# A change to a kernel

A Trainium2 kernel in raw Bass. Each change is traced through the code before it is run; then its result is given, and at the end why.

## The inputs

From the reference program:

~~~python
kernel_name = 'mk_metaformer_d1_conv_nchw256_r2_97c587'
~~~

The reference program's inputs, by name, type and shape:

~~~text
x: float32 [8, 128, 32, 32]
L0_conv_wq: float32 [256, 128, 1, 1]
L0_conv_wk: float32 [256, 128, 3, 3]
L0_conv_wv: float32 [256, 128, 3, 3]
L0_conv_mix: float32 [8, 8]
L0_conv_wo: float32 [256, 256, 1, 1]
L0_conv_bo: float32 [256]
L0_ffn_Wr: float32 [128, 8]
L0_ffn_br: float32 [8]
L0_ffn_ln_g: float32 [8, 128]
L0_ffn_ln_b: float32 [8, 128]
L0_ffn_W1: float32 [8, 128, 512]
L0_ffn_b1: float32 [8, 512]
L0_ffn_W2: float32 [8, 512, 128]
L0_ffn_b2: float32 [8, 128]
~~~

## The kernel

This version passes the check below. Parts that the changes do not touch are left out, as marked.

~~~python
import numpy as np
import concourse.bass as bass
from concourse import mybir
from contextlib import ExitStack
B, C, IMG = 8, 128, 32
TOK = IMG * IMG
HEADS, DH = 8, 32
INNER = HEADS * DH
TAPS = 9
PAD = IMG + 2
EXP, HID = 8, 512
SCALE = DH ** -0.5
P = 128
NB = 512
KC = TOK // P
QC = NB // P
UNITS = HEADS * TOK // NB
# ... lines 18 to 30 left out
AHEAD = KC - 2
# ... lines 32 to 36 left out
def wait(eng, sem, count):
    if isinstance(count, int) and count <= 0:
        return
    eng.wait_ge(sem, count)
def build(nc, x, wq, wk, wv, mix, wo, bo, wr, br, ln_g, ln_b, w1, b1, w2, b2,
# ... lines 42 to 54 left out
    with ctx:
        attn = ExitStack()
        def sem(name):
            return ctx.enter_context(nc.semaphore(name))
        def keep(name, shape, dt):
            return ctx.enter_context(nc.sbuf_tensor(name, shape, dt))
        def a_sb(name, shape, dt):
            return attn.enter_context(nc.sbuf_tensor(name, shape, dt))
        PVT = ctx.enter_context(nc.psum_tensor("PVT", [P, 2 * NB], f32))
        PV = [PVT[:, i * NB:(i + 1) * NB] for i in range(2)]
        ST = [ctx.enter_context(nc.psum_tensor(f"ST{i}", [P, NB], f32)) for i in range(2)]
# ... lines 66 to 71 stand in the diff
        ones_row = keep("ones_row", [1, P], f32)
        vec_row = keep("vec_row", [EXP, 3, C], f32)
# ... lines 74 to 107 left out
        src = a_sb("src", [P, 4, 2, TOK], f32)
# ... lines 109 to 112 left out
        cos_sb = a_sb("cos_sb", [P, TOK], f32)
# ... lines 114 to 117 left out
        Eh = a_sb("Eh", [P, KC, NB], f32r)
        El = a_sb("El", [P, KC, NB], f32r)
        E32 = a_sb("E32", [P, 4, NB], f32)
# ... lines 121 to 127 left out
        tmp = a_sb("tmp", [P, 2, NB], f32)
        rs = a_sb("rs", [P, 3, KC], f32)
        eg = a_sb("eg", [P, 2, NB], f32)
        mix_row = a_sb("mix_row", [HEADS, HEADS], f32)
        mix_col = a_sb("mix_col", [P, 2, HEADS], f32)
        mix_wide = tmp[0:HEADS, 0, 0:INNER]
        bo_sb = a_sb("bo_sb", [P, 2], f32)
        hbo = a_sb("hbo", [P, 1], f32)
        raw = src[:, :, :, :].rearrange("p a b c -> p (a b c)")
        RAWC = C * TAPS
        raw_c = [[raw[:, (2 * w + oc) * RAWC:(2 * w + oc + 1) * RAWC] for oc in range(2)] for w in range(2)]
        raw_q = [raw[:, 4 * RAWC + oc * C:4 * RAWC + (oc + 1) * C] for oc in range(2)]
        raw_o = [raw[:, 4 * RAWC + 2 * C + oc * INNER:4 * RAWC + 2 * C + (oc + 1) * INNER] for oc in range(2)]
        def ln_x(n):
# ... lines 142 to 149 stand in the diff
        attn_end.close()
        wraw = keep("wraw", [P, 2 * EXP * HID], f32)
# ... lines 152 to 200 left out
        s_cent = sem("s_cent")
# ... lines 202 to 209 left out
        s_cv = sem("s_cv")
        s_rot = sem("s_rot")
        s_rf = sem("s_rf")
        s_rr = sem("s_rr")
        s_rhi = sem("s_rhi")
        s_rlo = sem("s_rlo")
        s_stk = [sem(f"s_stk{i}") for i in range(2)]
        s_vt = sem("s_vt")
# ... lines 218 to 227 left out
        s_ex = sem("s_ex")
        s_eh = sem("s_eh")
# ... lines 230 to 256 left out
        s_pr = sem("s_pr")
# ... lines 258 to 296 left out
        def _(sp):
# ... lines 298 to 305 left out
            sp.dma_start(cos_sb[:, :], rot_cos).then_inc(s_tload, 16)
# ... lines 307 to 313 left out
            sp.dma_start(wr_sb[:, :], wr).then_inc(t_vec, 16)
            sp.dma_start(br_row[:, :], br.rearrange("(a n) -> a n", a=1)).then_inc(t_vec, 16)
# ... lines 316 to 323 stand in the diff
                for row, part in enumerate((0, 0, 1)):
                    sp.dma_start(f(qst[par][row * DH:(row + 1) * DH, :]), src[r:r + DH, part, c, :]).then_inc(s_stk[par], 16)
# ... lines 326 to 336 left out
            def batch(b, prev=None, more=True):
                stacks(b, 0)
                if prev is not None:
# ... lines 340 to 358 left out
            wait(sp, s_cv, 12 * B)
# ... lines 360 to 420 left out
        def _(pool):
# ... lines 422 to 433 left out
            nc.gpsimd.memset(vt[0][:, 0:P], 1.0).then_inc(s_const, 1)
            pool.wait_ge(s_const, 11)
            nc.gpsimd.affine_select(out=vt[0][:, 0:P], in_=vt[0][:, 0:P], compare_op=ALU.is_gt, fill=0.0,
                                    base=0, pattern=[[1, P]], channel_multiplier=-1).then_inc(s_tri, 1)
            nc.gpsimd.iota(code[:, :, :], [[-NTOK, 2], [-P, KC]], base=2 * NTOK, channel_multiplier=-1,
                           allow_small_or_imprecise_dtypes=True).then_inc(s_tri, 1)
            nc.gpsimd.iota(ebase[:, :], [[NTOK, EXP]], base=0, channel_multiplier=0,
# ... lines 441 to 451 stand in the diff
                cols = slice(u % 2 * NB, (u % 2 + 1) * NB)
                wait(pool, s_acc, b * ADDS + 2 * u - 7 + c if u >= 4 else b * ADDS)
# ... lines 454 to 460 stand in the diff
                nc.gpsimd.tensor_tensor(a, a, s, ALU.add).then_inc(s_rr, 1)
            def paired(n):
# ... lines 463 to 470 left out
            def scatter(n, i):
                c, g = i // KC, i % KC
                nc.gpsimd.indirect_dma_start(
                    out=rows_d[:, :], out_offset=bass.IndirectOffsetOnAxis(ap=slot[:, i:i + 1], axis=0),
                    in_=xr[c][:, g, :], in_offset=None).then_inc(s_sc[c], 16)
            def unit(b, u, prev):
# ... lines 477 to 506 stand in the diff
            wait(pool, s_o, 2 * UNITS * B)
            nc.gpsimd.iota(thr[:, :], [[NB, 2 * EXP]], base=0, channel_multiplier=0,
# ... lines 509 to 518 left out
            for i in range(2 * KC):
                scatter(B - 1, i)
            def index(j):
# ... lines 522 to 524 left out
                nc.gpsimd.tensor_scalar(idx[j % XR][:, :], xrow[j % XR][:, :, C], -1.0, float(2 * NTOK),
                                        ALU.mult, ALU.add).then_inc(t_ix, 1)
# ... lines 527 to 541 left out
        for w in range(2):
            for oc in range(2):
                for t3 in range(3):
                    cols = (slice(None), w, slice(3 * t3, 3 * t3 + 3), slice(oc * P, (oc + 1) * P))
# ... lines 546 to 548 left out
        for kk in range(2):
            cols = (slice(None), kk, slice(None))
# ... lines 551 to 554 left out
        def _(pe):
# ... lines 556 to 569 left out
            def prepare(n, k, M):
                if k == 2:
                    wait(pe, s_xt, (n + 1) * 16)
                if k == 3:
                    pe.wait_ge(s_cent, n * 2 + 1)
# ... lines 575 to 591 left out
            img = [t[:, :].rearrange("p (y x) -> p y x", x=PAD) for t in (xh, xl)]
            def conv(b, g, taps=None):
# ... lines 594 to 602 stand in the diff
                    m = [i[:, hf * 16 + dy:hf * 16 + dy + 16, dx:dx + IMG] for i in img]
                    if kind == 0:
                        w = [s[:, c * P:(c + 1) * P] for s in (wqh, wql)]
                    else:
                        w = [s[:, kind - 1, t, c * P:(c + 1) * P] for s in (wch, wcl)]
                    last = split3(o, w[0], w[1], m[0], m[1], t == every[0], t == every[-1])
                if t == every[-1]:
                    last.then_inc(s_cv, 1)
            def out_project(n, hf):
                pe.wait_ge(s_olo, n * 4 + 2 * hf + 2)
                for o in range(2):
                    for c in range(2):
                        cols = slice(o * P, (o + 1) * P)
                        last = split3(OB[hf][o], woh[:, c, cols], wol[:, c, cols],
# ... lines 617 to 623 left out
            def route_logits(n):
                pe.wait_ge(s_xr, n + 1)
                for j in range(KC):
                    last = mm(PV[0][:, j * EXP:(j + 1) * EXP], xg[:, j * P:(j + 1) * P], wr_c[:, :], True, True)
                last.then_inc(s_rt, 1)
# ... lines 629 to 634 left out
            def v_transpose(b, g):
                pe.wait_ge(s_vt, b * 4 + g + 1)
                if g >= 2:
                    wait(pe, s_vlo, b * 4 + g - 1)
                for j in range(QC):
                    last = nc.tensor.transpose(PV[g % 2][:, j * P:(j + 1) * P], vt[g % 2][:, j * P:(j + 1) * P], ident[:, :])
                last.then_inc(s_vT, 1)
            def max_scores(b, u, i, M, free):
                n, (par, _) = b * UNITS + u, heads_of(u)
                if i == 0 and u % 2 == 0:
                    wait(pe, s_stk[par], b * 384 + (u // 4 + 1) * 96)
                wait(pe, s_l, free)
                q = u % 2 * NB + i * P
                for j in range(2):
                    last = mm(M[:, j * NB:(j + 1) * NB], qst[par][0:MROW, q:q + P],
                              kst[par][0:MROW, j * NB:(j + 1) * NB], True, True)
                last.then_inc(s_mx, 1)
# ... lines 652 to 658 left out
            def scores(b, u, kc):
# ... lines 660 to 662 left out
                wait(pe, s_ex, KC * n + kc - 1)
                mm(ST[kc % 2][:, :], kst[par][:, kc * P:(kc + 1) * P], qst[par][:, cols], True, True).then_inc(s_st, 1)
            def values(b, u, kc):
                n = b * UNITS + u
                wait(pe, *low(n, kc))
                for c in range(2):
# ... lines 669 to 672 left out
                    cols = slice(c * P, (c + 1) * P)
# ... lines 674 to 678 left out
            def unit(b, u, prev, more):
                n = b * UNITS + u
                for kc in range(KC):
                    values(b, u, kc)
                    if kc < 2:
                        scores(b, u, kc + AHEAD)
                    elif u < UNITS - 1:
# ... lines 686 to 688 left out
                    if kc == 1:
                        if u < UNITS - 2:
                            pe.wait_ge(s_mrow, n + 2)
                            max_scores(b, u + 2, 2, MA, 4 * n + 9)
                        if more and u == UNITS - 4:
                            pe.wait_ge(s_l, 4 * n + 10)
                            prepare(b + 1, 2, MB)
                        if more and u == UNITS - 2:
                            pe.wait_ge(s_xn, (b + 1) * 3 + 0)
                            prepare(b + 1, 5, MB)
                    if kc == 3 and u < UNITS - 2:
# ... lines 700 to 708 stand in the diff
                        if more and u == UNITS - 3:
                            pe.wait_ge(s_l, 4 * n + 12)
                            prepare(b + 1, 4, MB)
                        if more and u == UNITS - 2:
                            prepare(b + 1, 6, MB)
# ... lines 714 to 726 stand in the diff
                    conv(b, g)
                if prev is not None:
                    out_project(prev, 0)
                conv(b, 4)
# ... lines 731 to 777 stand in the diff
            pe.wait_ge(s_const, 8)
            pe.wait_ge(s_trir, 1)
# ... lines 780 to 783 left out
            wait(pe, s_cent, 2)
# ... lines 785 to 860 left out
            pe.wait_ge(s_pr, B + 1)
# ... lines 862 to 877 left out
        def _(act):
            def copy(o, i, func=ACT.Copy, **kw):
                return nc.scalar.activation(o, i, func, **kw)
            act.wait_ge(s_const, 8)
            copy(identr[:, :], ident[:, :]).then_inc(s_idr, 1)
            act.wait_ge(s_tri, 1)
            copy(tri[:, :], vt[0][:, 0:P]).then_inc(s_trir, 1)
            def weights(gs):
                for g in gs:
                    hi, _, srcs = setup[g]
                    act.wait_ge(s_wT, g + 1)
                    copy(hi, conv_bank(g)[:, 0:len(srcs) * P].rearrange("p (a o) -> p a o", o=P),
                         scale=SCALE if g == QG else 1.0).then_inc(s_wThi, 1)
            def square(n):
                act.wait_ge(s_cent, 2 * n + 2)
                copy(ln_s(n), ln_x(n), ACT.Square).then_inc(s_sq, 1)
            def input_hi(n):
                act.wait_ge(s_xn, 3 * n + 3)
                inner = xh[:, :].rearrange("p (y x) -> p y x", x=PAD)[:, 1:IMG + 1, 1:IMG + 1]
                copy(inner, ln_x(n).rearrange("p (y x) -> p y x", x=IMG)).then_inc(s_xhi, 1)
# ... lines 898 to 904 stand in the diff
            def gate_tanh(n, hf):
# ... lines 906 to 915 stand in the diff
                copy(vh[:, 4 * hf:4 * hf + 4, c * P:(c + 1) * P],
                     PV[g % 2][:, :].rearrange("p (j o) -> p j o", o=P)).then_inc(s_vhi, 1)
            def row_copy(b, u):
                n, (par, cols) = b * UNITS + u, heads_of(u)
                act.wait_ge(s_mt, n + 1)
                copy(qst[par][MROW:SROW, cols], MA[0:2, 0:NB]).then_inc(s_mrow, 1)
            def sums(b, u, i, M):
# ... lines 923 to 925 left out
                copy(M[:, :], M[:, :], ACT.Exp, bias=nmax[:, par, i:i + 1], accum_out=rsum[:, par, i:i + 1]).then_inc(s_l, 1)
            def exps(b, u, kc):
# ... lines 928 to 933 stand in the diff
                act.wait_ge(s_o, 2 * n + c + 1)
                if u >= 2:
                    wait(act, s_acc, b * ADDS + 2 * u - 5 + c if u >= 3 else b * ADDS)
                    copy(tmp[:, c, :], PV[c], scale=mix_col[:, c, h:h + 1]).then_inc(s_ev, 1)
                else:
                    wait(act, s_olo, b * 4)
                    copy(acc[:, c, u % 2 * NB:(u % 2 + 1) * NB], PV[c], scale=mix_col[:, c, h:h + 1]).then_inc(s_ev, 1)
            def row_transposed(n):
                act.wait_ge(s_rx, n + 1)
                if isinstance(n, int) and n == B - 1:
                    wait(act, s_sc[0], 16 * KC * n)
                else:
                    act.wait_ge(s_xt, 16 * n + 32)
                wait(act, s_fill, 16 * (NROWS // FILL))
                copy(xr[0][:, :, 0:C], PVT[:, :].rearrange("p (a c) -> p a c", c=C)).then_inc(s_xr, 1)
# ... lines 949 to 952 left out
            def second_exp(n):
                act.wait_ge(s_rd, n + 1)
                copy(r_e[:, :], r_d[:, :], ACT.Exp).then_inc(s_re, 1)
            def unit(b, u, prev, more):
                for kc in range(KC):
# ... lines 958 to 960 left out
                    if kc < 2:
                        exps(b, u, kc + AHEAD)
                    elif u < UNITS - 1:
# ... lines 964 to 966 left out
                    if kc == 0 and u < UNITS - 2:
                        sums(b, u + 2, 1, MB)
                    if kc == 2 and u < UNITS - 2:
# ... lines 970 to 976 stand in the diff
                            second_exp(prev)
                        if u in (3, 4) and kc in (1, 3, 5, 7):
                            row_norm(prev, 4 * u - 12 + kc // 2)
                    if more and u == UNITS - 3 and kc == 0:
                        square(b + 1)
                    if more and u == UNITS - 1 and kc == 1:
                        input_hi(b + 1)
            def batch(b, prev=None, more=True):
                if prev is not None:
                    out_hi(prev, 0)
                rot_hi(b, 0)
                if prev is not None:
                    out_hi(prev, 1)
                for g in range(1, 4):
                    rot_hi(b, g)
                if prev is not None:
                    gate_tanh(prev, 0)
                rot_hi(b, 4)
# ... lines 995 to 1027 stand in the diff
            square(0)
            weights(range(0, 6))
# ... lines 1030 to 1037 left out
            def weights_hi(experts):
                for e in experts:
                    copy(w1h[:, e, :], w1raw[:, e, :], scale=vec_col[:, 0, e:e + 1]).then_inc(t_whi, 1)
                    copy(w2h[:, e, :],
                         w2raw[:, e, :, :].rearrange("p k d -> p (k d)")).then_inc(t_whi, 1)
            def input_split(j):
# ... lines 1044 to 1046 left out
                copy(xnh[j % 2][:, :], XT[j % 2]).then_inc(t_xnh, 1)
            def gelus(j):
                i = j % 2
                for k in range(HK):
# ... lines 1051 to 1054 left out
                    copy(h32[:, i, k, :], H[k], ACT.Gelu, bias=f(wt[0][i][:, 2 * HID + k:2 * HID + k + 1])).then_inc(t_gl, 1)
# ... lines 1056 to 1059 left out
            def y_out(j):
                act.wait_ge(t_y, j + 1)
                wait(act, t_yt, j - 1)
                copy(yev[j % 2][:, :], Y, ACT.Identity, bias=f(wt[1][j % 2][:, 2 * HID:2 * HID + 1])).then_inc(t_ye, 1)
# ... lines 1064 to 1086 left out
        def _(dve):
# ... lines 1088 to 1090 left out
            def weights(gs):
                for g in gs:
                    hi, lo, srcs = setup[g]
                    dve.wait_ge(s_wThi, g + 1)
                    stt(lo, conv_bank(g)[:, 0:len(srcs) * P].rearrange("p (a o) -> p a o", o=P), SCALE if g == QG else 1.0,
                        f(hi), ALU.mult, ALU.subtract).then_inc(s_wTlo, 1)
# ... lines 1097 to 1107 left out
            def prepare(n, k, M):
                half = slice((k - 2) % 3 * NB, ((k - 2) % 3 + 1) * NB)
                if k in (2, 3):
                    wait(dve, s_mean, n * 2 + k - 1)
                    tt(ln_x(n)[:, half], xt[:, half], M[:, 0:NB], ALU.subtract).then_inc(s_cent, 1)
# ... lines 1113 to 1115 left out
                if k in (5, 6):
                    wait(dve, s_rbc, n * 2 + k - 4)
                    tt(ln_x(n)[:, half], ln_x(n)[:, half], M[:, 0:NB], ALU.mult).then_inc(s_xn, 1)
                if k == 7:
                    dve.wait_ge(s_xn, n * 3 + 2)
                    tt(ln_x(n), ln_x(n), pos_sb[:, :], ALU.add).then_inc(s_xn, 1)
            def input_lo(n):
                dve.wait_ge(s_xhi, n + 1)
                hi, lo = (t[:, :].rearrange("p (y x) -> p y x", x=PAD)[:, 1:IMG + 1, 1:IMG + 1] for t in (xh, xl))
# ... lines 1125 to 1141 stand in the diff
                tt(ol[hf], acc[:, :, hf * NB:(hf + 1) * NB], f(oh[hf]), ALU.subtract).then_inc(s_olo, 2)
            def gate(n, hf):
                cols = slice(hf * NB, (hf + 1) * NB)
                base = n * 4 + hf * 2
                dve.wait_ge(s_eg, n * 2 + hf + 1)
                ts(eg[:, hf, :], eg[:, hf, :], 1.0, 0.5, ALU.add, ALU.mult).then_inc(s_gch, 1)
                dve.wait_ge(s_gch, base + 1)
                stt(eg[:, hf, :], OB[hf][0], bo_sb[:, 0:1], eg[:, hf, :], ALU.add, ALU.mult).then_inc(s_gch, 1)
                dve.wait_ge(s_gch, base + 2)
                dve.wait_ge(s_xg, n * 16 + 16)
                tt(xg[:, cols], xg[:, cols], eg[:, hf, :], ALU.add).then_inc(s_gate, 1)
            def v_lo(b, g):
                c, hf = g // 2, g % 2
                at = (slice(None), slice(4 * hf, 4 * hf + 4), slice(c * P, (c + 1) * P))
                dve.wait_ge(s_vhi, b * 4 + g + 1)
                tt(vl[at], PV[g % 2][:, :].rearrange("p (j o) -> p j o", o=P), f(vh[at]), ALU.subtract).then_inc(s_vlo, 1)
            def take_max(b, u, i, M):
                n, par = b * UNITS + u, u % 2
                dve.wait_ge(s_mx, 4 * n + i + 1)
                nc.vector.tensor_reduce(nmax[:, par, i:i + 1], M[:, :], AX, ALU.max, negate=True).then_inc(s_red, 1)
            def shifts(b, u, part):
# ... lines 1163 to 1165 left out
                if part == 0:
# ... lines 1167 to 1170 left out
                    ts(q, m, ROOT, None, ALU.add).then_inc(s_ch, 1)
                    dve.wait_ge(s_ch, base + 2)
                    ts(y, y.bitcast(i32), -126.5 * 2 ** 23, LN_BITS, ALU.add, ALU.mult).then_inc(s_ch, 1)
# ... lines 1174 to 1177 left out
                if part == 1:
                    dve.wait_ge(s_ch, base + 6)
                    stt(m, m, -ROOT, q, ALU.add, ALU.mult).then_inc(s_ch, 1)
                    dve.wait_ge(s_ch, base + 7)
                    tt(y, m, m, ALU.mult).then_inc(s_ch, 1)
                    dve.wait_ge(s_ch, base + 8)
                    ts(q, y, LN_FIT[0], LN_FIT[1], ALU.mult, ALU.add).then_inc(s_ch, 1)
                    dve.wait_ge(s_ch, base + 9)
                    tt(q, q, y, ALU.mult).then_inc(s_ch, 1)
                    dve.wait_ge(s_ch, base + 10)
                    stt(q, q, LN_FIT[2], m, ALU.add, ALU.mult).then_inc(s_ch, 1)
                    dve.wait_ge(s_ch, base + 11)
                    tt(z, z, q, ALU.subtract).then_inc(s_ch, 1)
                if part == 2:
                    wait(dve, s_mt, n - 1)
                    dve.wait_ge(s_ch, base + 12)
                    nc.vector.tensor_copy(mc[:, par, :, 0], z).then_inc(s_ch, 1)
                    dve.wait_ge(s_ch, base + 13)
# ... lines 1196 to 1202 stand in the diff
            def each(v):
                return v.rearrange("p (o e) -> p o e", o=1).to_broadcast([P, KC, EXP])
            all3 = (slice(None),) * 3
            def logits(n):
                dve.wait_ge(s_rt, n + 1)
                nc.vector.tensor_copy(lg[:, :, :].rearrange("p a e -> p (a e)"), PV[0][:, 0:KC * EXP]).then_inc(s_lg, 1)
            def route(n, s):
# ... lines 1210 to 1215 left out
                if s == 5:
                    dve.wait_ge(s_rk, base + 8)
                    tt(r_e[:, :], bst[:, :, 0], bst[:, :, 3], ALU.add).then_inc(s_rk, 1)
# ... lines 1219 to 1221 left out
                if s == 9:
                    dve.wait_ge(s_rk, base + 17)
                    ts(nv[:, 0:KC], var, 1e-5, None, ALU.add).then_inc(s_rk, 1)
                    ts(nv[:, KC:2 * KC], var, 1.0 + 1e-5, 1e-10, ALU.mult, ALU.add).then_inc(s_rk, 1)
                if s == 10:
                    dve.wait_ge(s_rk, base + 19)
                    ts(ny[:, :].bitcast(i32), nv[:, :].bitcast(i32), -0.5, float(0x5f3759df), ALU.mult, ALU.add).then_inc(s_rk, 1)
                if 11 <= s <= 19:
                    wait(dve, s_rk, base + 9 + s)
                    if s % 3 == 2:
                        stt(nt[:, :], ny[:, :], -0.5, ny[:, :], ALU.mult, ALU.mult).then_inc(s_rk, 1)
                    if s % 3 == 0:
                        tt(nt[:, :], nt[:, :], nv[:, :], ALU.mult).then_inc(s_rk, 1)
                    if s % 3 == 1:
                        stt(ny[:, :], nt[:, :], 1.5, ny[:, :], ALU.add, ALU.mult).then_inc(s_rk, 1)
                if s == 20:
                    dve.wait_ge(s_rk, base + 29)
                    stt(shift[:, :], bmv[:, :, 0], -1.0, factor, ALU.mult, ALU.mult).then_inc(s_fac, 1)
                    dve.wait_ge(s_lg, n + 1)
                    tt(lg[all3], lg[all3], over(r1), ALU.mult).then_inc(s_rk, 1)
                if s == 21:
                    dve.wait_ge(s_rk, base + 30)
                    tt(lg[all3], lg[all3], each(br_sb[:, :]), ALU.add).then_inc(s_rk, 1)
# ... lines 1245 to 1250 left out
                if s == 24:
                    dve.wait_ge(s_rk, base + 33)
                    tt(r_c[all3], r_c[all3], each(rank_sb[:, :]), ALU.mult).then_inc(s_rk, 1)
# ... lines 1254 to 1259 left out
                if s == 27:
                    dve.wait_ge(s_rk, base + 36)
                    stt(r_l2[all3], r_o1[all3], -3.0e38, lg[all3], ALU.mult, ALU.add).then_inc(s_rk, 1)
# ... lines 1263 to 1269 left out
                if s == 30:
                    dve.wait_ge(s_rk, base + 39)
                    tt(r_c[all3], r_c[all3], each(rank_sb[:, :]), ALU.mult).then_inc(s_rk, 1)
# ... lines 1273 to 1278 left out
                if s == 33:
                    dve.wait_ge(s_rk, base + 42)
                    tt(mask[:, 0:KC * EXP].rearrange("p (a e) -> p a e", e=EXP), r_o1[all3], r_o2[all3], ALU.add).then_inc(s_mk, 1)
                if s == 37:
                    dve.wait_ge(s_px, n + 1)
                    dve.wait_ge(s_pr, n + 1)
                    tt(r_sl[all3], MB[:, 0:KC * EXP].rearrange("p (a e) -> p a e", e=EXP), each(run[:, :]), ALU.add).then_inc(s_rk, 1)
                    dve.wait_ge(s_rk, base + 43)
                    tt(run[:, :], run[:, :], MB[:, KC * EXP:MW], ALU.add).then_inc(s_pr, 1)
                if s == 38:
                    dve.wait_ge(s_re, n + 1)
                    ts(r_s[:, :], r_e[:, :], 1.0, None, ALU.add).then_inc(s_rk, 1)
# ... lines 1291 to 1293 left out
                if s == 40:
                    dve.wait_ge(s_rk, base + 45)
                    tt(xr[1][:, :, C + 1], r_e[:, :], xr[0][:, :, C + 1], ALU.mult).then_inc(s_rk, 1)
                    nc.vector.tensor_copy(xr[0][:, :, C], code[:, 0, :]).then_inc(s_rk, 1)
                    nc.vector.tensor_copy(xr[1][:, :, C], code[:, 1, :]).then_inc(s_rk, 1)
                if s == 41:
                    dve.wait_ge(s_rk, base + 48)
                    ts(code[:, :, :], code[:, :, :], float(-TOK), None, ALU.add).then_inc(s_rk, 1)
                    tt(r_c[all3], r_o1[all3], r_sl[all3], ALU.mult).then_inc(s_rk, 1)
                if s == 42:
                    dve.wait_ge(s_rk, base + 50)
                    nc.vector.tensor_reduce(slotf[:, 0, :], r_c[all3], AX, ALU.add).then_inc(s_rk, 1)
                    tt(r_l2[all3], r_o2[all3], r_sl[all3], ALU.mult).then_inc(s_rk, 1)
                if s == 43:
                    dve.wait_ge(s_rk, base + 52)
                    nc.vector.tensor_reduce(slotf[:, 1, :], r_l2[all3], AX, ALU.add).then_inc(s_rk, 1)
                if s == 44:
                    dve.wait_ge(s_rk, base + 53)
# ... lines 1312 to 1318 stand in the diff
                    if prev is not None and u == 5 and kc <= 6:
                        route(prev, 38 + kc)
                    if kc < 3:
                        exp_lo(b, u, kc + 5)
                    elif u < UNITS - 1:
# ... lines 1324 to 1335 stand in the diff
                        if u == UNITS - 4 and kc in (1, 5):
                            prepare(b + 1, 2 + kc // 4, MB)
                        if u == UNITS - 3 and kc == 5:
                            prepare(b + 1, 4, MB)
                        if u == UNITS - 2 and kc in (1, 5):
                            prepare(b + 1, 5 + kc // 4, MB)
                        if u == UNITS - 2 and kc == 6:
                            prepare(b + 1, 7, MB)
                        if u == UNITS - 1 and kc == 3:
                            input_lo(b + 1)
            def batch(b, prev=None, more=True):
                rotate(b, 0)
                if prev is not None:
                    out_lo(prev, 0)
                rotate(b, 1)
                rot_lo(b, 0)
                if prev is not None:
                    out_lo(prev, 1)
                rotate(b, 2)
                rot_lo(b, 1)
# ... lines 1356 to 1397 stand in the diff
            prepare(0, 2, MA)
            prepare(0, 3, MA)
# ... lines 1400 to 1412 left out
            ts(hbo[:, :], bo_sb[:, 1:2], 0.5, None, ALU.mult).then_inc(s_mix, 1)
# ... lines 1414 to 1417 left out
            nc.vector.tensor_copy(run[:, :], ebase[:, :]).then_inc(s_pr, 1)
# ... lines 1419 to 1425 left out
            def weights_lo(experts):
                for e in experts:
                    dve.wait_ge(t_whi, 2 * e + 2)
                    stt(w1l[:, e, :], w1raw[:, e, :], vec_col[:, 0, e:e + 1], f(w1h[:, e, :]),
                        ALU.mult, ALU.subtract).then_inc(t_wlo, 1)
                    tt(w2l[:, e, :], w2raw[:, e, :, :].rearrange("p k d -> p (k d)"), f(w2h[:, e, :]),
                       ALU.subtract).then_inc(t_wlo, 1)
            def tile_list():
                dve.wait_ge(t_cst, 4)
                dve.wait_ge(s_pr, B + 1)
# ... lines 1436 to 1440 left out
                def cols(v, m, n):
# ... lines 1442 to 1453 left out
                stt(r_list[:, :], jt[:, :], float(NB), r_f[:, :], ALU.mult, ALU.add).then_inc(t_list, 1)
# ... lines 1455 to 1467 left out
            def weight_out(j):
# ... lines 1469 to 1472 left out
                tt(yrow[j % YR][:, :, :], YT.rearrange("p (i d) -> p i d", d=C), w, ALU.mult).then_inc(t_yw, 1)
            def add_out(t):
# ... lines 1475 to 1480 left out
                tt(ob[t % 4].rearrange("c (p i) -> c i p", i=4), XT[t % 2].rearrange("c (i p) -> c i p", i=4),
                   mid_sb[:, b, hf * NB:(hf + 1) * NB].rearrange("c (p i) -> c i p", i=4), ALU.add).then_inc(t_ob, 1)
# ... lines 1483 to 1491 left out
            tt(b1_col[:, :], ST[1][:, 0:EXP * HK], b1_col[:, :], ALU.add).then_inc(t_colv, 1)
# ... lines 1493 to 1543 left out
        args.append(nc.dram_tensor(name, a.shape, _mybir.dt.from_np(a.dtype), kind="ExternalInput").ap())
# ... lines 1545 to 1552 left out
~~~

## The check

Each version is built for the chip and then run in the instruction-level simulator with its race detector on. The run must end, and the outputs must be finite and agree with the reference within bounds. A version can fail by a data race, a semaphore race, a deadlock, NaN or inf, wrong values, a read of memory that it has not written, or a refusal by the build. The simulator fills memory that was never written with NaN and refuses most reads of bytes that still belong to an earlier tile. The race detector takes semaphore waits and drains, with what follows from them, as order. Queue order serves between TensorE's matmuls and transposes, except in the row-tile case below; on another engine it does not order a compute instruction's write after an earlier compute instruction's read, whatever the distance. It also counts as data races, when nothing orders them, two engines on one PSUM bank and 32-partition quadrant, reads included; two matmuls from different row tiles of one tiling mode into one bank and quadrant; and two Pool instructions in which different Q7 cores both read or both write the same 16 partitions, the cores being counted from each operand's start partition. A wait on an engine's compute instruction covers its earlier compute instructions. Most reads of SBUF or PSUM bytes last written under another tensor's name are refused, padding included.

## Change 1, to the kernel above

~~~diff
--- before.py
+++ after.py
@@ -66,6 +66,7 @@
         MA, MB = (ctx.enter_context(nc.psum_tensor(f"M{i}", [P, 2 * NB], f32)) for i in "AB")
         def conv_bank(g):
             return [ST[0][:, :], ST[1][:, :], MB[:, 0:NB], MB[:, NB:2 * NB]][g % 4]
+        turn = [0, 1, 2, 3, 4, 5, 10, 11, 6, 7, 8, 9]
         ident = keep("ident", [P, P], f32)
         mean_w = keep("mean_w", [P, P], f32)
         mean_c = keep("mean_c", [P, 2], f32)
@@ -142,8 +143,8 @@
             return acc[:, 0, :] if isinstance(n, int) and n == 0 else src[:, 0, 0, :]
         def ln_s(n):
             return acc[:, 1, :] if isinstance(n, int) and n == 0 else src[:, 1, 0, :]
-        rot_a = [E32[:, 2 * i, :] for i in range(2)]
-        rot_s = [E32[:, 2 * i + 1, :] for i in range(2)]
+        rot_a = [E32[:, 2 * (g % 2), :] for g in range(6)] + [tmp[:, 0, :], eg[:, 0, :]]
+        rot_s = [E32[:, 2 * (g % 2) + 1, :] for g in range(6)] + [tmp[:, 1, :], eg[:, 1, :]]
         vt = [a_sb(f"vt{i}", [P, NB], f32) for i in range(2)]
         oh, ol = ([t[:, 4 + 2 * hf:6 + 2 * hf, :] for hf in range(2)] for t in (Eh, El))
         attn_end = attn.pop_all()
@@ -316,8 +317,8 @@
             sp.dma_start(rank_row[:, :], rank).then_inc(t_vec, 16)
             def stacks(b, h):
                 par, c, r = h % 2, h // 4, h % 4 * DH
-                if h == 0:
-                    sp.wait_ge(s_rlo, b * 8 + 6)
+                if h % 4 == 0:
+                    wait(sp, s_rlo, b * 8 + 6 + h // 2)
                 wait(sp, s_st, (b * UNITS + 2 * h - 2) * KC)
                 for row, part in enumerate((2, 3, 2)):
                     sp.dma_start(f(kst[par][row * DH:(row + 1) * DH, :]), src[r:r + DH, part, c, :]).then_inc(s_stk[par], 16)
@@ -441,11 +442,14 @@
                            allow_small_or_imprecise_dtypes=True).then_inc(s_tri, 1)
             ready = [pool.alloc_register(f"ready{i}") for i in range(2)]
             def cast(b, u, kc):
+                if kc in (1, 7):
+                    return
+                i = [1, None, 0, 1, 0, 1, 0][kc]
                 if isinstance(b, int):
                     pool.wait_ge(s_ex, KC * (b * UNITS + u) + kc + 1)
                 else:
-                    pool.wait_ge(s_ex, ready[kc % 2])
-                    pool.reg_add(ready[1 - kc % 2], ready[kc % 2], 1)
+                    pool.wait_ge(s_ex, ready[i])
+                    pool.reg_add(ready[1 - i], ready[i], 2 if kc in (0, 6) else 1)
                 nc.gpsimd.tensor_copy(Eh[:, kc, :], E32[:, kc % 4, :]).then_inc(s_eh, 1)
             def add(b, u, c):
                 n = b * UNITS + u
@@ -454,7 +458,7 @@
                 pool.wait_ge(s_ev, 2 * n + c + 1)
                 nc.gpsimd.tensor_tensor(acc[:, c, cols], acc[:, c, cols], tmp[:, c, :], ALU.add).then_inc(s_acc, 1)
             def rotate(b, g):
-                a, s = rot_a[g % 2], rot_s[g % 2]
+                a, s = rot_a[g], rot_s[g]
                 pool.wait_ge(s_rf, b * 8 + g + 1)
                 nc.gpsimd.tensor_tensor(s, s, sin_sb[:, g % 2 * NB:(g % 2 + 1) * NB], ALU.mult).then_inc(s_rot, 1)
                 pool.wait_ge(s_rot, b * 8 + g + 1)
@@ -477,30 +481,34 @@
                 for kc in range(KC):
                     if prev is not None and u == 6 and kc == 0:
                         paired(prev)
-                    if prev is not None and u == 6 and kc == 1:
+                    if prev is not None and u == 6 and kc == 4:
                         placed(prev)
                     if kc < 2:
                         cast(b, u, kc + AHEAD)
                     elif u < UNITS - 1:
                         cast(b, u + 1, kc - 2)
-                    if kc in (0, 3) and u >= 3:
-                        add(b, u - 1, kc // 3)
+                    if kc in (1, 3) and u >= 3:
+                        add(b, u - 1, kc // 2)
                     if prev is not None and u == 6 and kc == 0:
                         row_pair(prev)
-                    if prev is not None and 6 <= u < 10 and kc % 2 == 1:
-                        scatter(prev, 4 * u - 24 + kc // 2)
+                    if prev is not None and 6 <= u < 12 and kc in (5, 6, 7) and 3 * u - 23 + kc < 2 * KC:
+                        scatter(prev, 3 * u - 23 + kc)
                 if u == UNITS - 1:
                     for c in range(2):
                         add(b, u, c)
             def batch(b, prev=None):
-                for g in range(8):
+                for g in range(6):
                     rotate(b, g)
-                for kc in range(AHEAD):
+                cast(b, 0, 0)
+                rotate(b, 6)
+                cast(b, 0, 2)
+                rotate(b, 7)
+                for kc in range(3, AHEAD):
                     cast(b, 0, kc)
                 for u in range(UNITS):
                     unit(b, u, prev)
             batch(0)
-            pool.reg_mov(ready[0], KC * UNITS + 1)
+            pool.reg_mov(ready[1], KC * UNITS + 1)
             with pool.Fori(1, B - 1) as b:
                 batch(b, b - 1)
             batch(B - 1, B - 2)
@@ -594,9 +602,12 @@
                 kind, c, hf = g // 4, g % 4 // 2, g % 2
                 if g == 0:
                     pe.wait_ge(s_xin, b + 1)
-                if g >= 4 and (taps is None or taps[0] == 0):
-                    wait(pe, s_rf, b * 8 + g - 3)
-                o = conv_bank(g).rearrange("p (y x) -> p y x", x=IMG)
+                if taps is None or taps[0] == 0:
+                    if 4 <= turn[g] < 10:
+                        wait(pe, s_rf, b * 8 + turn[g] - 3)
+                    elif turn[g] >= 10:
+                        wait(pe, s_vt, b * 4 + turn[g] - 9)
+                o = conv_bank(turn[g]).rearrange("p (y x) -> p y x", x=IMG)
                 every = [4] if kind == 0 else list(range(TAPS))
                 for t in taps or every:
                     dy, dx = t // 3, t % 3
@@ -700,9 +711,9 @@
                         if more and u == UNITS - 4:
                             pe.wait_ge(s_cent, (b + 1) * 2 + 1)
                         max_scores(b, u + 2, 3, MB, 4 * n + 10)
+                    if kc == 4 and u < UNITS - 3:
+                        max_scores(b, u + 3, 0, MA, 4 * n + 11)
                     if kc == 5:
-                        if u < UNITS - 3:
-                            max_scores(b, u + 3, 0, MA, 4 * n + 11)
                         if more and u == UNITS - 4:
                             pe.wait_ge(s_l, 4 * n + 12)
                             prepare(b + 1, 3, MB)
@@ -714,13 +725,12 @@
                         if prev is not None and u == 4:
                             pe.wait_ge(s_l, 4 * n + 12)
                             prefix(prev)
-                    if kc == KC - 1:
-                        if u < UNITS - 3:
-                            if prev is not None and u == 4:
-                                pe.wait_ge(s_pr, prev + 2)
-                            if more and u == UNITS - 4:
-                                pe.wait_ge(s_cent, (b + 1) * 2 + 2)
-                            max_scores(b, u + 3, 1, MB, 4 * n + 12)
+                    if kc == 6 and u < UNITS - 3:
+                        if prev is not None and u == 4:
+                            pe.wait_ge(s_pr, prev + 2)
+                        if more and u == UNITS - 4:
+                            pe.wait_ge(s_cent, (b + 1) * 2 + 2)
+                        max_scores(b, u + 3, 1, MB, 4 * n + 12)
             def batch(b, prev=None, more=True):
                 n = b * UNITS
                 for g in range(4):
@@ -731,47 +741,48 @@
                 conv(b, 5)
                 if prev is not None:
                     out_project(prev, 1)
-                conv(b, 6)
-                conv(b, 7, range(0, 5))
+                conv(b, 8)
+                conv(b, 9)
                 if prev is not None:
                     pe.wait_ge(s_gate, prev * 2 + 2)
                 max_scores(b, 0, 0, MA, 4 * n)
-                conv(b, 7, range(5, TAPS))
                 if prev is not None:
                     route_rows(prev)
+                conv(b, 10, range(0, 5))
                 max_scores(b, 0, 1, MA, 4 * n + 1)
-                conv(b, 8, range(0, 5))
+                conv(b, 10, range(5, TAPS))
+                if prev is not None:
+                    route_logits(prev)
                 max_scores(b, 0, 2, MA, 4 * n + 2)
-                if prev is not None:
-                    route_logits(prev)
-                conv(b, 8, range(5, TAPS))
+                conv(b, 11, range(0, 5))
                 max_scores(b, 0, 3, MA, 4 * n + 3)
-                conv(b, 9, range(0, 5))
-                max_scores(b, 1, 0, MA, 4 * n + 4)
-                conv(b, 9, range(5, TAPS))
                 if prev is not None:
                     pe.wait_ge(s_lg, prev + 1)
                 v_transpose(b, 0)
+                conv(b, 11, range(5, TAPS))
+                max_scores(b, 1, 0, MA, 4 * n + 4)
+                v_transpose(b, 1)
+                conv(b, 6, range(0, 5))
                 max_row(b, 0, 4 * n + 5)
-                conv(b, 10, range(0, 5))
+                conv(b, 6, range(5, TAPS))
                 pe.wait_ge(s_mrow, n + 1)
                 max_scores(b, 1, 1, MA, 4 * n + 5)
-                pe.wait_ge(s_vt, b * 4 + 2)
+                pe.wait_ge(s_vt, b * 4 + 4)
                 scores(b, 0, 0)
+                v_transpose(b, 2)
+                conv(b, 7, range(0, 3))
                 scores(b, 0, 1)
-                conv(b, 10, range(5, TAPS))
-                v_transpose(b, 1)
                 max_scores(b, 1, 2, MA, 4 * n + 6)
+                conv(b, 7, range(3, 6))
+                v_transpose(b, 3)
                 scores(b, 0, 2)
-                conv(b, 11, range(0, 5))
                 max_scores(b, 1, 3, MA, 4 * n + 7)
+                conv(b, 7, range(6, TAPS))
                 scores(b, 0, 3)
-                conv(b, 11, range(5, TAPS))
-                v_transpose(b, 2)
                 scores(b, 0, 4)
                 max_scores(b, 2, 0, MA, 4 * n + 8)
-                v_transpose(b, 3)
                 scores(b, 0, 5)
+                pe.wait_ge(s_rf, b * 8 + 8)
                 max_scores(b, 2, 1, MB, 4 * n + 8)
                 for u in range(UNITS):
                     unit(b, u, prev, more)
@@ -898,7 +909,7 @@
             def rot_hi(b, g):
                 kind, c, hf = g // 4, g % 4 // 2, g % 2
                 act.wait_ge(s_rr, b * 8 + g + 1)
-                copy(src[:, 2 * kind, c, hf * NB:(hf + 1) * NB].bitcast(f32r), rot_a[g % 2]).then_inc(s_rhi, 1)
+                copy(src[:, 2 * kind, c, hf * NB:(hf + 1) * NB].bitcast(f32r), rot_a[g]).then_inc(s_rhi, 1)
             def out_hi(n, hf):
                 wait(act, s_acc, ADDS * (n + 1))
                 copy(oh[hf], acc[:, :, hf * NB:(hf + 1) * NB]).then_inc(s_ohi, 1)
@@ -906,10 +917,10 @@
                 act.wait_ge(s_wo, n * 2 + hf + 1)
                 copy(eg[:, hf, :], OB[hf][1], ACT.Tanh, bias=hbo[:, 0:1], scale=0.5).then_inc(s_eg, 1)
             def v_copy(b, g):
-                act.wait_ge(s_cv, b * 12 + 8 + g + 1)
+                act.wait_ge(s_cv, b * 12 + 6 + g + 1)
                 if g >= 2:
                     wait(act, s_vT, b * 4 + g - 1)
-                copy(vt[g % 2][:, :], conv_bank(g)).then_inc(s_vt, 1)
+                copy(vt[g % 2][:, :], conv_bank(turn[8 + g])).then_inc(s_vt, 1)
             def v_hi(b, g):
                 c, hf = g // 2, g % 2
                 act.wait_ge(s_vT, b * 4 + g + 1)
@@ -928,6 +939,8 @@
                 n = b * UNITS + u
                 wait(act, *(low(n, kc - 4) if kc >= 4 else low(n - 1, kc + 4)))
                 act.wait_ge(s_st, KC * n + kc + 1)
+                if kc in (1, 7):
+                    copy(Eh[:, kc, :], ST[1][:, :], ACT.Exp)
                 copy(E32[:, kc % 4, :], ST[kc % 2][:, :], ACT.Exp).then_inc(s_ex, 1)
             def evict(b, u, c):
                 n, h = b * UNITS + u, u // 2
@@ -970,7 +983,7 @@
                         sums(b, u + 2, 2, MA)
                     if kc == 4 and u < UNITS - 2:
                         sums(b, u + 2, 3, MB)
-                    if kc == 6 and u < UNITS - 3:
+                    if kc == 5 and u < UNITS - 3:
                         sums(b, u + 3, 0, MA)
                     if prev is not None:
                         if u == 4 and kc == 1:
@@ -995,33 +1008,33 @@
                 rot_hi(b, 5)
                 if prev is not None:
                     gate_tanh(prev, 1)
-                rot_hi(b, 6)
+                v_copy(b, 0)
+                v_copy(b, 1)
+                if prev is not None:
+                    row_transposed(prev)
                 sums(b, 0, 0, MA)
-                rot_hi(b, 7)
-                if prev is not None:
-                    row_transposed(prev)
                 sums(b, 0, 1, MA)
+                v_copy(b, 2)
                 sums(b, 0, 2, MA)
-                v_copy(b, 0)
                 sums(b, 0, 3, MA)
+                v_hi(b, 0)
+                v_copy(b, 3)
                 sums(b, 1, 0, MA)
-                v_copy(b, 1)
+                v_hi(b, 1)
                 row_copy(b, 0)
-                v_hi(b, 0)
                 sums(b, 1, 1, MA)
                 exps(b, 0, 0)
+                v_hi(b, 2)
                 exps(b, 0, 1)
-                v_copy(b, 2)
-                v_hi(b, 1)
                 sums(b, 1, 2, MA)
+                rot_hi(b, 6)
+                v_hi(b, 3)
                 exps(b, 0, 2)
                 sums(b, 1, 3, MA)
                 exps(b, 0, 3)
-                v_copy(b, 3)
-                v_hi(b, 2)
+                rot_hi(b, 7)
                 exps(b, 0, 4)
                 sums(b, 2, 0, MA)
-                v_hi(b, 3)
                 exps(b, 0, 5)
                 for u in range(UNITS):
                     unit(b, u, prev, more)
@@ -1125,17 +1138,17 @@
                 tt(lo, ln_x(n).rearrange("p (y x) -> p y x", x=IMG), f(hi), ALU.subtract).then_inc(s_xin, 1)
             swap = [i ^ 1 for i in range(32)]
             def rotate(b, g):
-                hf, bank = g % 2, conv_bank(g)
-                dve.wait_ge(s_cv, b * 12 + g + 1)
-                if g >= 2:
+                hf, bank = g % 2, conv_bank(turn[g])
+                dve.wait_ge(s_cv, b * 12 + turn[g] + 1)
+                if 2 <= g < 6:
                     wait(dve, s_rlo, b * 8 + g - 1)
-                tt(rot_a[g % 2], bank, cos_sb[:, hf * NB:(hf + 1) * NB], ALU.mult)
-                nc.vector.stream_shuffle(rot_s[g % 2], bank, swap).then_inc(s_rf, 1)
+                tt(rot_a[g], bank, cos_sb[:, hf * NB:(hf + 1) * NB], ALU.mult)
+                nc.vector.stream_shuffle(rot_s[g], bank, swap).then_inc(s_rf, 1)
             def rot_lo(b, g):
                 kind, c, hf = g // 4, g % 4 // 2, g % 2
                 cols = slice(hf * NB, (hf + 1) * NB)
                 dve.wait_ge(s_rhi, b * 8 + g + 1)
-                tt(src[:, 2 * kind + 1, c, cols].bitcast(f32r), rot_a[g % 2], src[:, 2 * kind, c, cols],
+                tt(src[:, 2 * kind + 1, c, cols].bitcast(f32r), rot_a[g], src[:, 2 * kind, c, cols],
                    ALU.subtract).then_inc(s_rlo, 1)
             def out_lo(n, hf):
                 dve.wait_ge(s_ohi, n * 2 + hf + 1)
@@ -1196,7 +1209,10 @@
                     tt(mc[:, par, :, 1], z, f(mc[:, par, :, 0]), ALU.subtract).then_inc(s_ch, 1)
             def exp_lo(b, u, kc):
                 n = b * UNITS + u
-                dve.wait_ge(s_eh, KC * n + kc + 1)
+                if kc in (1, 7):
+                    dve.wait_ge(s_ex, KC * n + kc + 1)
+                else:
+                    wait(dve, s_eh, 6 * n + max(kc, 1))
                 tt(El[:, kc, :], E32[:, kc % 4, :], f(Eh[:, kc, :]), ALU.subtract).then_inc(s_lo, 1)
             def over(v):
                 return v.rearrange("p (a o) -> p a o", o=1).to_broadcast([P, KC, EXP])
@@ -1312,7 +1328,7 @@
                     nc.vector.tensor_copy(slot[:, :], slotf[:, :, :].rearrange("p c a -> p (c a)")).then_inc(s_slot, 1)
             def unit(b, u, prev, more):
                 for kc in range(KC):
-                    if u < UNITS - 2 and kc == 6:
+                    if u < UNITS - 2 and kc == 7:
                         shifts(b, u + 2, 1)
                     if prev is not None and 8 * u + kc + 1 <= 33:
                         route(prev, 8 * u + kc + 1)
@@ -1324,12 +1340,12 @@
                         exp_lo(b, u + 1, kc - 3)
                     if u < UNITS - 2 and kc == 5:
                         shifts(b, u + 2, 0)
-                    if u < UNITS - 2 and kc == 6:
+                    if u < UNITS - 2 and kc == 7:
                         shifts(b, u + 2, 2)
                     if u < UNITS - 2 and kc in (1, 3):
                         take_max(b, u + 2, 2 + kc // 2, MA if kc == 1 else MB)
-                    if u < UNITS - 3 and kc in (5, 7):
-                        take_max(b, u + 3, kc // 2 - 2, MA if kc == 5 else MB)
+                    if u < UNITS - 3 and kc in (4, 6):
+                        take_max(b, u + 3, kc // 2 - 2, MA if kc == 4 else MB)
                     if prev is not None and u == 4 and kc == 5:
                         route(prev, 37)
                     if more:
@@ -1356,42 +1372,42 @@
                 rotate(b, 3)
                 rot_lo(b, 2)
                 rot_lo(b, 3)
-                if prev is not None:
-                    gate(prev, 0)
                 rotate(b, 4)
                 rot_lo(b, 4)
+                if prev is not None:
+                    gate(prev, 0)
                 rotate(b, 5)
                 rot_lo(b, 5)
-                rotate(b, 6)
                 if prev is not None:
                     gate(prev, 1)
-                rot_lo(b, 6)
                 take_max(b, 0, 0, MA)
-                rotate(b, 7)
-                rot_lo(b, 7)
                 take_max(b, 0, 1, MA)
+                if prev is not None:
+                    logits(prev)
                 take_max(b, 0, 2, MA)
-                if prev is not None:
-                    logits(prev)
                 take_max(b, 0, 3, MA)
                 for part in range(3):
                     shifts(b, 0, part)
+                v_lo(b, 0)
                 take_max(b, 1, 0, MA)
-                v_lo(b, 0)
+                v_lo(b, 1)
+                rotate(b, 6)
                 take_max(b, 1, 1, MA)
                 exp_lo(b, 0, 0)
-                v_lo(b, 1)
+                v_lo(b, 2)
+                exp_lo(b, 0, 1)
                 take_max(b, 1, 2, MA)
-                exp_lo(b, 0, 1)
+                rot_lo(b, 6)
+                v_lo(b, 3)
                 exp_lo(b, 0, 2)
                 take_max(b, 1, 3, MA)
-                exp_lo(b, 0, 3)
+                rotate(b, 7)
                 for part in range(3):
                     shifts(b, 1, part)
-                v_lo(b, 2)
+                exp_lo(b, 0, 3)
                 take_max(b, 2, 0, MA)
                 exp_lo(b, 0, 4)
-                v_lo(b, 3)
+                rot_lo(b, 7)
                 take_max(b, 2, 1, MB)
                 for u in range(UNITS):
                     unit(b, u, prev, more)
~~~

### Trace

1. Hunks in diff order.
- `turn` is added; it gives each conv group a position.
- `rot_a`/`rot_s` get eight entries: 6 in `tmp`, 7 in `eg`.
- `stacks` waits on `s_rlo` at h = 0 and h = 4.
- Pool `cast` skips kc 1 and 7 and re-steps the `ready` registers. `add`, `placed` and `scatter` move, and rotate 6 and 7 sit between casts.
- PE `conv` takes its bank and guard from `turn`; `max_scores` for u+3 moves to kc 4 and 6; the batch prologue is reordered to conv 0-5, 8-11, 6, 7.
- ACT: `v_copy` thresholds and banks change, `exps` writes `Eh` itself for kc 1 and 7, sums for u+3 move to kc 5, and the prologue is reordered.
- DVE: `rotate`, `rot_lo` and `exp_lo` thresholds change, `shifts` and `take_max` move, and the prologue is reordered.

2. Does `turn` keep banks and counts together? Conv issue order 0,1,2,3,4,5,8,9,10,11,6,7 gives positions 0..11, matching `turn[8]=6`, `turn[11]=9`, `turn[6]=10`, `turn[7]=11`. Position 4 waits `s_rf` >= 8b+1 (rotate 0 has read ST0). Position 9 waits 8b+6 (rotate 5 has read ST1). Positions 10 and 11 wait `s_vt` >= 4b+1 and 4b+2, the copies out of the MB halves used by positions 6 and 7. ST0/ST1 of positions 8 and 9 are freed by `pe.wait_ge(s_vt, b * 4 + 4)` before `scores(b, 0, 0)`. MB is freed by `s_rf` >= 8b+8 before `max_scores(b, 2, 1, MB, ...)`. Banks agree.

3. Do the cast counters agree? Casts per unit run 0,2,3,4,5,6. `ready[1]` starts at 129 = KC·16+1. kc 0 waits 129 and sets `ready[0]`=131; kc 2 waits 131 and sets 132; kc 3 waits 132, kc 4 133, kc 5 134, kc 6 135, which sets `ready[1]`=137, the next unit's kc 0. `exp_lo` waits 6n+max(kc,1): kc 0 gives 1, kc 2 gives 2, kc 6 gives 6, each the matching cast. The counts hold.

4. May ACT overwrite `Eh[:, 1]` and `Eh[:, 7]`? `exps(u, 1)` waits for `scores(u, 1)`, which PE issues at kc 3 of unit u-1 after `values(u-1, 1)`. `scores(u, 7)` comes at kc 1 of unit u, after `values(u-1, 7)`. Those values waited on `low`, so DVE's read is over too. PE matmuls complete in program order, as the Trainium skill's TensorE page states. The `s_ex` increment on the second activation covers the first. Closed.

5. Are `tmp` and `eg` free for rotate 6 and 7? `out_lo(prev, ...)` follows `s_ohi`, behind `wait(act, s_acc, ADDS * (n + 1))`, so the adds that read `tmp` are over. `rotate(b, 7)` waits `s_cv` for position 11, issued after `pe.wait_ge(s_gate, prev * 2 + 2)`, so gate's reads of `eg` are over. Any setup ordering for `mix_wide` in `tmp` is left out. For evict at u >= 2, `rot_lo(b, 6)` precedes `exp_lo(b, 0, 2)`, which `values(b, 0, 2)` waits for. The printed part closes.

6. Can the prologues advance together? Take b = 0, n = 0, prev None.
PE after conv 9: `max_scores(b, 0, 0, MA, 0)`; conv 10 taps 0-4; `max_scores(b, 0, 1, MA, 1)`; conv 10 taps 5-8; `max_scores(b, 0, 2, MA, 2)`; conv 11 taps 0-4; `max_scores(b, 0, 3, MA, 3)`; `v_transpose(b, 0)`.
ACT after rot_hi 5: `v_copy(b, 0)`, `v_copy(b, 1)`, `sums(b, 0, 0, MA)`, `sums(b, 0, 1, MA)`, `v_copy(b, 2)`, `sums(b, 0, 2, MA)`.

7. Values. `v_copy(0)` waits `s_cv` >= 7 and `v_copy(1)` >= 8; convs 8 and 9 supply them. Their `g >= 2` wait does not apply. `sums(0, 0)` makes `s_l` = 1, so PE passes the second max. `sums(0, 1)` makes `s_l` = 2, so PE passes the third max, runs conv 11 taps 0-4 and reaches `wait(pe, s_l, free)` with free = 3.
ACT is now at `v_copy(b, 2)`. `s_cv` >= 9 is met, since conv 10 is done. Then `if g >= 2: wait(act, s_vT, b * 4 + g - 1)` gives `s_vT` >= 1. The helper skips only counts <= 0, so this wait is real.

8. Who can raise `s_vT` to 1? Its printed increment is `last.then_inc(s_vT, 1)` in `v_transpose`, and the first call is `v_transpose(b, 0)`, after the fourth `max_scores`. That one needs `s_l` >= 3. The third `s_l` increment is in `sums(b, 0, 2, MA)`, behind the blocked `v_copy(b, 2)` on ACT. PE waits for ACT and ACT waits for PE.

9. Could the cycle be loosened? Might `s_l` start above zero? The thresholds 4n, 4n+1, ... count one per sums call from zero, and each printed call adds one. Might `TensorE` pass a blocked matmul? The skill page says only LDWEIGHTS is pulled ahead, while matmuls stay in program order. In the old order `v_copy(b, 2)` came after `exps(b, 0, 1)`, when the first transpose was already issued, so the old text had no such cycle. DVE cannot help: after `take_max(b, 0, 2)` it sits at `take_max(b, 0, 3)`, needing the fourth max.

10. Remaining places. `stacks` waits `s_rlo` 8b+6 at h = 0, met by rot_lo 0-5; at h = 4 it waits 8b+8, and channel block 1's last two groups are those of rotate 6 and 7. Scatter index 3u-23+kc runs 0,1,2 at u = 6 up to 15 at u = 11, kc 5: all sixteen once. In early batch 0, `v_copy(b, 0)` overwrites the triangle in `vt[0]`; its reader raised `s_trir`, on which PE waits before the convs, so `s_cv` orders it.

11. Weighing: banks, counters and aliases close on the printed lines. The ACT/PE cycle in the first prologue holds on every schedule, with nothing found failing before it. The forecast is a hang in batch 0, with ACT on `s_vT` >= 1 and PE on `s_l` >= 3.

Verdict before the run: it deadlocks (chance of passing: 2 in 100).

### Result

The version deadlocked.

~~~text
DeadlockException: Deadlock detected!
simulate(): machine quiescent with 70 timeline(s) still parked — deadlock:
  core 0 I-12903: parked on SemWait { wait: SyncWait { sync_type: semaphore, id: 131, ant_name: Some("s_vT"), wait_mode: sem_ge_imm, wait_value: Some(1), wait_reg: None }, receive_overhead_ns: 8 }
  core 0 I-16880: parked on SemWait { wait: SyncWait { sync_type: semaphore, id: 134, ant_name: Some("s_mx"), wait_mode: sem_ge_imm, wait_value: Some(4), wait_reg: None }, receive_overhead_ns: 7 }
[cut]
~~~

## Trying a fix

Steps 6 to 8 already found this fault. The message parks one timeline on `s_vT` >= 1, the wait of `v_copy(b, 2)`, and another on `s_mx` >= 4, that of `take_max(b, 0, 3, MA)`. The rest, with the `s_l` wait of PE, is cut. With PE's order kept, `v_copy(b, 2)` must follow `sums(b, 0, 2, MA)`.

~~~diff
--- before.py
+++ after.py
@@ -1015,7 +1015,7 @@
                 sums(b, 0, 0, MA)
                 sums(b, 0, 1, MA)
-                v_copy(b, 2)
                 sums(b, 0, 2, MA)
                 sums(b, 0, 3, MA)
+                v_copy(b, 2)
                 v_hi(b, 0)
                 v_copy(b, 3)
~~~

`sums(b, 0, 2, MA)` now brings `s_l` to 4n+3 first, so PE issues the fourth max and `v_transpose(b, 0)`, and `v_copy(b, 2)` follows. `v_copy(b, 3)` needs the second transpose, behind only `s_l` >= 4n+4, which `sums(b, 0, 3, MA)` has given. The `s_vt` order and its thresholds stay. The remaining prologue waits close when followed in order. The risk is a second fault hidden until now, in a unit or a left-out line. A pass is likelier. Chance of passing: 83 in 100.

The patched version passed the check.

The run confirms that the cycle is gone; the patched version was not run on a chip. The patch cures the fault and gives up only the place of `v_copy(b, 2)` ahead of two `sums`. One place earlier, between `sums(b, 0, 2, MA)` and `sums(b, 0, 3, MA)`, would also break the cycle. "behind only `s_l` >= 4n+4" is not exact: `v_transpose(b, 1)` also waits for `s_vt` >= 4b+2, already met.

## Why change 1 failed

The deciding rule comes from the code: two in-order queues, each holding the other's increment behind its wait. In the kernel before the change, `v_copy(b, 2)` stood after `exps(b, 0, 1)`, behind the first transpose. A chip would hang too (not run), since the Trainium skill's TensorE page lets only weight loads be pulled ahead and calls ACT strict FIFO.

The trace in hindsight. The forecast was right, and by the real cause. Steps 7 and 8 decided it, and step 9 also placed DVE rightly. One detail of step 1 is false: the `s_rhi` wait in `rot_lo` keeps its threshold `b * 8 + g + 1`, and only its buffer index changes; the forecast does not rest on it. Step 4 leaned on `low` and on the left-out `scores` call for kc >= 2, and step 5 left the setup use of `mix_wide` open. The patched version keeps those lines, so the check found no fault in them; that says nothing of the chip. No second fault showed.

To carry over. When prologues of several in-order engines are reordered together, walk the queues side by side with semaphore values. For each wait that moved earlier, or whose producer moved later, such as the buffer-reuse wait on `s_vT` in `v_copy`, check that its producer is not queued behind a wait which this engine satisfies only later, directly or through another engine.
